# Row indices for the accumulating home gathers supplied ahead of each lap, with a padded index table and finer low-part splits of the resident weights

A Trainium2 kernel in raw Bass, reviewed for correctness before it was run.

## The reference

~~~python
import numpy as np
import jax
import jax.numpy as jnp
def _softmax(x, axis=-1):
    return jax.nn.softmax(x, axis=axis)
def _gelu(x):
    return jax.nn.gelu(x, approximate=True)
def _silu(x):
    return jax.nn.silu(x)
def _sigmoid(x):
    return jax.nn.sigmoid(x)
def _layernorm(x, axis=-1, eps=1e-05):
    m = jnp.mean(x, axis=axis, keepdims=True)
    v = jnp.var(x, axis=axis, keepdims=True)
    return (x - m) / jnp.sqrt(v + eps)
def _scatter_add(tgt, idx, src, axis=0):
    return tgt.at[idx].add(src)
def _segment_sum(src, seg, n):
    return jax.ops.segment_sum(src, seg, n)
kernel_name = 'mk_rec_standalone_d1_rec_r8_f955ca'
def setup_inputs(seed: int=0):
    np.random.seed(seed)
    _w = jnp.asarray
    def _rec_inputs():
        import jax
        import jax.numpy as jnp
        _rk = jax.random.key(seed)
        r_user_rep = -0.000928989 + 1.00043 * jax.random.normal(jax.random.fold_in(_rk, 1), (512, 512), jnp.float32)
        r_indices = jnp.stack([jax.random.randint(jax.random.fold_in(jax.random.fold_in(_rk, 2), 0), (512,), 55, 99965, jnp.int32), jax.random.randint(jax.random.fold_in(jax.random.fold_in(_rk, 2), 1), (512,), 48, 12496, jnp.int32), jax.random.randint(jax.random.fold_in(jax.random.fold_in(_rk, 2), 2), (512,), 45, 99915, jnp.int32), jax.random.randint(jax.random.fold_in(jax.random.fold_in(_rk, 2), 3), (512,), 60, 99946, jnp.int32), jax.random.randint(jax.random.fold_in(jax.random.fold_in(_rk, 2), 4), (512,), 7, 99948, jnp.int32), jax.random.randint(jax.random.fold_in(jax.random.fold_in(_rk, 2), 5), (512,), 33, 99999, jnp.int32), jax.random.randint(jax.random.fold_in(jax.random.fold_in(_rk, 2), 6), (512,), 75, 99987, jnp.int32), jax.random.randint(jax.random.fold_in(jax.random.fold_in(_rk, 2), 7), (512,), 20, 99950, jnp.int32), jax.random.randint(jax.random.fold_in(jax.random.fold_in(_rk, 2), 8), (512,), 14, 99970, jnp.int32), jax.random.randint(jax.random.fold_in(jax.random.fold_in(_rk, 2), 9), (512,), 36, 99989, jnp.int32), jax.random.randint(jax.random.fold_in(jax.random.fold_in(_rk, 2), 10), (512,), 4, 99993, jnp.int32), jax.random.randint(jax.random.fold_in(jax.random.fold_in(_rk, 2), 11), (512,), 56, 99973, jnp.int32), jax.random.randint(jax.random.fold_in(jax.random.fold_in(_rk, 2), 12), (512,), 15, 99974, jnp.int32), jax.random.randint(jax.random.fold_in(jax.random.fold_in(_rk, 2), 13), (512,), 97, 99986, jnp.int32), jax.random.randint(jax.random.fold_in(jax.random.fold_in(_rk, 2), 14), (512,), 23, 99998, jnp.int32), jax.random.randint(jax.random.fold_in(jax.random.fold_in(_rk, 2), 15), (512,), 57, 99994, jnp.int32), jax.random.randint(jax.random.fold_in(jax.random.fold_in(_rk, 2), 16), (512,), 6, 12495, jnp.int32), jax.random.randint(jax.random.fold_in(jax.random.fold_in(_rk, 2), 17), (512,), 1, 12469, jnp.int32), jax.random.randint(jax.random.fold_in(jax.random.fold_in(_rk, 2), 18), (512,), 24, 99879, jnp.int32), jax.random.randint(jax.random.fold_in(jax.random.fold_in(_rk, 2), 19), (512,), 200, 99973, jnp.int32), jax.random.randint(jax.random.fold_in(jax.random.fold_in(_rk, 2), 20), (512,), 89, 12495, jnp.int32), jax.random.randint(jax.random.fold_in(jax.random.fold_in(_rk, 2), 21), (512,), 68, 99881, jnp.int32), jax.random.randint(jax.random.fold_in(jax.random.fold_in(_rk, 2), 22), (512,), 2, 99901, jnp.int32), jax.random.randint(jax.random.fold_in(jax.random.fold_in(_rk, 2), 23), (512,), 74, 12479, jnp.int32), jax.random.randint(jax.random.fold_in(jax.random.fold_in(_rk, 2), 24), (512,), 53, 99950, jnp.int32), jax.random.randint(jax.random.fold_in(jax.random.fold_in(_rk, 2), 25), (512,), 69, 99982, jnp.int32), jax.random.randint(jax.random.fold_in(jax.random.fold_in(_rk, 2), 26), (512,), 175, 99910, jnp.int32), jax.random.randint(jax.random.fold_in(jax.random.fold_in(_rk, 2), 27), (512,), 135, 99953, jnp.int32), jax.random.randint(jax.random.fold_in(jax.random.fold_in(_rk, 2), 28), (512,), 19, 99994, jnp.int32), jax.random.randint(jax.random.fold_in(jax.random.fold_in(_rk, 2), 29), (512,), 122, 99955, jnp.int32), jax.random.randint(jax.random.fold_in(jax.random.fold_in(_rk, 2), 30), (512,), 8, 99927, jnp.int32), jax.random.randint(jax.random.fold_in(jax.random.fold_in(_rk, 2), 31), (512,), 13, 99979, jnp.int32), jax.random.randint(jax.random.fold_in(jax.random.fold_in(_rk, 2), 32), (512,), 120, 99930, jnp.int32), jax.random.randint(jax.random.fold_in(jax.random.fold_in(_rk, 2), 33), (512,), 5, 99972, jnp.int32), jax.random.randint(jax.random.fold_in(jax.random.fold_in(_rk, 2), 34), (512,), 81, 99879, jnp.int32), jax.random.randint(jax.random.fold_in(jax.random.fold_in(_rk, 2), 35), (512,), 2, 99958, jnp.int32), jax.random.randint(jax.random.fold_in(jax.random.fold_in(_rk, 2), 36), (512,), 2, 99998, jnp.int32), jax.random.randint(jax.random.fold_in(jax.random.fold_in(_rk, 2), 37), (512,), 57, 99983, jnp.int32), jax.random.randint(jax.random.fold_in(jax.random.fold_in(_rk, 2), 38), (512,), 63, 99987, jnp.int32), jax.random.randint(jax.random.fold_in(jax.random.fold_in(_rk, 2), 39), (512,), 35, 99956, jnp.int32), jax.random.randint(jax.random.fold_in(jax.random.fold_in(_rk, 2), 40), (512,), 1, 12490, jnp.int32), jax.random.randint(jax.random.fold_in(jax.random.fold_in(_rk, 2), 41), (512,), 27, 99969, jnp.int32), jax.random.randint(jax.random.fold_in(jax.random.fold_in(_rk, 2), 42), (512,), 0, 12495, jnp.int32), jax.random.randint(jax.random.fold_in(jax.random.fold_in(_rk, 2), 43), (512,), 25, 99926, jnp.int32), jax.random.randint(jax.random.fold_in(jax.random.fold_in(_rk, 2), 44), (512,), 28, 99839, jnp.int32), jax.random.randint(jax.random.fold_in(jax.random.fold_in(_rk, 2), 45), (512,), 5, 99986, jnp.int32), jax.random.randint(jax.random.fold_in(jax.random.fold_in(_rk, 2), 46), (512,), 20, 99986, jnp.int32), jax.random.randint(jax.random.fold_in(jax.random.fold_in(_rk, 2), 47), (512,), 4, 99981, jnp.int32), jax.random.randint(jax.random.fold_in(jax.random.fold_in(_rk, 2), 48), (512,), 55, 99954, jnp.int32), jax.random.randint(jax.random.fold_in(jax.random.fold_in(_rk, 2), 49), (512,), 21, 99978, jnp.int32)], axis=1)
        return (r_user_rep, r_indices)
    r_user_rep, r_indices = _rec_inputs()
    def _L0_rec_setup():
        import jax, jax.numpy as jnp
        import numpy as np
        key = jax.random.key(seed)
        ks = jax.random.split(key, 6)
        B, K, V, H = (256, 50, 12500, 512)
        return {'user_rep': jax.random.normal(ks[0], (B, H), dtype=jnp.float32), 'indices': jax.random.randint(ks[1], (B, K), 0, V, dtype=jnp.int64), 'item_embeddings': jax.random.normal(ks[2], (V, H), dtype=jnp.float32), 'W_fuse': jax.random.normal(ks[3], (2 * H, H), dtype=jnp.float32) * (1.0 / np.sqrt(2 * H)), 'b_fuse': jnp.zeros((H,), dtype=jnp.float32), 'W_proj': jax.random.normal(ks[4], (H, V), dtype=jnp.float32) * (1.0 / np.sqrt(H)), 'b_proj': jnp.zeros((V,), dtype=jnp.float32)}
    _L0_rec_all = _L0_rec_setup()
    _L0_rec_in = {k: v for k, v in _L0_rec_all.items() if k in ('item_embeddings', 'W_fuse', 'b_fuse', 'W_proj', 'b_proj')}
    del _L0_rec_all
    return {'r_user_rep': r_user_rep, 'r_indices': r_indices, 'L0_rec_item_embeddings': _L0_rec_in['item_embeddings'], 'L0_rec_W_fuse': _L0_rec_in['W_fuse'], 'L0_rec_b_fuse': _L0_rec_in['b_fuse'], 'L0_rec_W_proj': _L0_rec_in['W_proj'], 'L0_rec_b_proj': _L0_rec_in['b_proj']}
def reference(r_user_rep, r_indices, L0_rec_item_embeddings, L0_rec_W_fuse, L0_rec_b_fuse, L0_rec_W_proj, L0_rec_b_proj):
    import jax
    import jax.numpy as jnp
    def _L0_rec_ref(user_rep, indices, item_embeddings, W_fuse, b_fuse, W_proj, b_proj):
        import jax, jax.numpy as jnp
        import numpy as np
        retrieved = jnp.mean(item_embeddings[indices], axis=1)
        fused_input = jnp.concatenate([user_rep, retrieved], axis=1)
        fused_rep = fused_input @ W_fuse + b_fuse
        logits = fused_rep @ W_proj + b_proj
        return logits
    y = _L0_rec_ref(r_user_rep, r_indices, L0_rec_item_embeddings, L0_rec_W_fuse, L0_rec_b_fuse, L0_rec_W_proj, L0_rec_b_proj)
    return y
_drawn_inputs = setup_inputs
def setup_inputs(seed=0):
    import zlib
    import numpy as np
    out = dict(_drawn_inputs(seed))
    spreads = {'L0_rec_b_fuse': (0.0, 0.1), 'L0_rec_b_proj': (0.0, 0.1)}
    factors = {}
    for name, (base, spread) in spreads.items():
        noise = np.random.default_rng([zlib.crc32(name.encode()), seed]).standard_normal(out[name].shape)
        drawn = base * np.exp(spread * noise) if base else spread * noise
        out[name] = jnp.asarray(drawn.astype(out[name].dtype))
    for name, factor in factors.items():
        out[name] = (out[name] * factor).astype(out[name].dtype)
    return out
~~~

## The kernel before

This version passed the check below.

~~~python
from contextlib import ExitStack
import concourse.bass as bass
from concourse import mybir
P = 128
F32 = mybir.dt.float32
F32R = mybir.dt.float32r
I32 = mybir.dt.int32
ALU = mybir.AluOpType
ACT = mybir.ActivationFunctionType
AX_X = mybir.AxisListType.X
TILES = 4
HK = 4
CHUNK = 500
RESIDENT = 8
PASSING = 17
STATIC = PASSING + 1
BASE = STATIC + 1
SORTED = 24
RING = 9
HOME_AT = 8
LAPS_AT = 12
DVE_FIRST = 9
PE_FIRST = PASSING - DVE_FIRST
AHEAD = 5
TURN_EVERY = RESIDENT + 1
HOME_AFTER = 14
OUT_SLOTS = 3
BIAS_SLOTS = 8
LO_ROW = 32
def retrieval_scores(nc, user_t_in, indices, table, w_fuse, b_fuse, last_item, w_proj, b_proj, out):
    H, B = user_t_in.shape
    K = indices.shape[1] // TILES
    V = table.shape[0]
    CHUNKS = V // CHUNK
    LAST = V - 1
    COLUMNS = SORTED + K
    assert B == TILES * P and H == HK * P and V % CHUNK == 0 and (CHUNKS - 1) % RESIDENT == 0
    assert BASE < SORTED < K and AHEAD + 2 * (RESIDENT - 2) == PASSING
    user_dram = user_t_in.rearrange("(k p) n -> k p n", p=P)
    wf_dram = w_fuse.rearrange("(s k p) n -> s p k n", s=2, p=P)
    wp_dram = w_proj.rearrange("(k p) v -> p k v", p=P)
    bp_dram = b_proj.rearrange("(a v) -> a v", a=1)
    out_dram = out.rearrange("(t p) v -> t p v", p=P)
    with ExitStack() as ctx:
        def sb(name, shape, dt=F32):
            return ctx.enter_context(nc.sbuf_tensor(name, shape, dt))
        def sem(name):
            return ctx.enter_context(nc.semaphore(name))
        w_hi = sb("w_hi", [P, RESIDENT, HK, CHUNK], F32R)
        w_lo = sb("w_lo", [P, RESIDENT, HK, CHUNK], F32R)
        w_raw = sb("w_raw", [P, 2, HK, CHUNK])
        f_hi = sb("f_hi", [P, TILES, HK, P], F32R)
        f_lo = sb("f_lo", [P, TILES, HK, P], F32R)
        ring = sb("ring", [P, RING, H])
        home = sb("home", [P, H])
        total = sb("total", [P, H])
        early = sb("early", [P, 2, HK, 512])
        user_t = early[:, 0, :, 0:B]
        wf_user = early[:, 1, :, 0:H]
        bias = early[:, :, :, :].rearrange("p a k n -> p (a k) n")
        wf_ret = sb("wf_ret", [P, HK, H])
        ret_t = sb("ret_t", [P, HK, P])
        out_sb = sb("out_sb", [P, OUT_SLOTS, CHUNK])
        idx = out_sb[:, 0, 0:TILES * K].bitcast(I32)
        key = out_sb[:, 0, TILES * K:2 * TILES * K]
        flags = out_sb[:, 1, 0:TILES * K]
        bias_rows = bias[:, RESIDENT - 1, 0:CHUNK]
        bias_split = f_lo[:, TILES - 1, :, :].rearrange("p k n -> p (k n)")[:, 0:CHUNK]
        bias_pick = f_hi[:, TILES - 1, 0, 0:RESIDENT]
        ones_row = out_sb[0:1, 1, TILES * K:TILES * K + P]
        kept = ([ret_t[:, k, :] for k in range(HK)] + [out_sb[:, 2, j * P:(j + 1) * P] for j in range(3)]
                + [out_sb[:, 1, CHUNK - P:CHUNK]])
        last_rows = sb("last_rows", [P, H])
        ident = sb("ident", [P, P])
        key_left = sb("key_left", [P, 2, K])
        key_sorted = sb("key_sorted", [P, SORTED])
        mask = sb("mask", [P, TILES, SORTED])
        rows = sb("rows", [P, TILES, COLUMNS], I32)
        lap_row = sb("lap_row", [P, 1], I32)
        n_inner = sb("n_inner", [P, TILES])
        most = sb("most", [1, TILES])
        over = sb("over", [1, 2, TILES])
        left = sb("left", [1, TILES])
        taken = sb("taken", [P, 2, TILES])
        laps_i = sb("laps_i", [1, TILES], I32)
        n_left = sb("n_left", [P, TILES])
        bf_col = sb("bf_col", [P, HK])
        banks = [ctx.enter_context(nc.psum_tensor(f"bank{i}", [P, 512], F32)) for i in range(8)]
        fused_ps = banks[0:HK]
        total_ps = banks[4]
        wide_ps = banks[5:8]
        first_ps = wide_ps[2]
        left_ps = wide_ps[1]
        phase2_ps = banks[0:TILES]
        first_idx_landed = sem("first_idx_landed")
        idx_landed = sem("idx_landed")
        user_landed = [sem(f"user_landed{k}") for k in range(HK)]
        wf_user_landed = [sem(f"wf_user_landed{k}") for k in range(HK)]
        wf_ret_landed = sem("wf_ret_landed")
        last_landed = sem("last_landed")
        bf_landed = sem("bf_landed")
        bias_rows_landed = sem("bias_rows_landed")
        bias_hi_ready = sem("bias_hi_ready")
        bias_lo_ready = sem("bias_lo_ready")
        w_landed = [[sem(f"w_landed{e}_{h}") for h in range(2)] for e in range(2)]
        bias_landed = [sem(f"bias_landed{s}") for s in range(BIAS_SLOTS)]
        out_stored = [sem(f"out_stored{s}") for s in range(OUT_SLOTS)]
        slot_landed = [sem(f"slot_landed{p}") for p in range(RING)]
        home_landed = [sem(f"home_landed{t}") for t in range(TILES)]
        lap_row_set = [sem(f"lap_row_set{t}") for t in range(TILES)]
        lap_landed = sem("lap_landed")
        zeroed = sem("zeroed")
        ident_ready = sem("ident_ready")
        ones_ready = sem("ones_ready")
        dve_step = sem("dve_step")
        rows_ready = sem("rows_ready")
        rest_ready = sem("rest_ready")
        counted = sem("counted")
        counts_moved = sem("counts_moved")
        laps_ready = sem("laps_ready")
        left_ready = sem("left_ready")
        left_spread = sem("left_spread")
        n_left_ready = sem("n_left_ready")
        mask_ready = sem("mask_ready")
        kept_ready = sem("kept_ready")
        added = sem("added")
        home_added = sem("home_added")
        last_added = sem("last_added")
        slot_summed = sem("slot_summed")
        user_fused = sem("user_fused")
        ret_turned = sem("ret_turned")
        ret_ready = sem("ret_ready")
        fused = sem("fused")
        f_hi_ready = sem("f_hi_ready")
        f_ready = sem("f_ready")
        hi_ready = sem("hi_ready")
        lo_ready = sem("lo_ready")
        projected = sem("projected")
        evacuated = sem("evacuated")
        first_evacuated = sem("first_evacuated")
        def place(t, i):
            return (PASSING * t + i) % RING
        def slot_uses(t, i):
            return (PASSING * t + i) // RING + 1
        def adds_done(t, i):
            return (DVE_FIRST + PASSING * (t - 1) if t else 0) + i + 1
        def turn_bank(t):
            return wide_ps[(TURN_EVERY * t - 2) % 3] if t else first_ps
        def group_bank(t, c):
            return wide_ps[(TURN_EVERY * t + c + (c == RESIDENT - 1 and t + 1 < TILES)) % 3]
        def group_of(t, c):
            return TILES * c + t if c >= RESIDENT else RESIDENT * t + c
        def wait_evacuated(engine, g):
            if g < RESIDENT:
                engine.wait_ge(first_evacuated, g + 1)
            else:
                engine.wait_ge(evacuated, g - RESIDENT + 1)
        block = ctx.enter_context(nc.Block())
        @block.sync
        def _(sp):
            def load_chunk(c):
                for h in range(2):
                    if c >= 2:
                        sp.wait_ge(lo_ready, 2 * (c - 2) + h + 1)
                    sp.dma_start(w_raw[:, c % 2, 2 * h:2 * h + 2, :],
                                 wp_dram[:, 2 * h:2 * h + 2, c * CHUNK:(c + 1) * CHUNK])\
                      .then_inc(w_landed[c % 2][h], 16)
            def load_bias(c):
                sp.dma_start(bias[:, c % BIAS_SLOTS:c % BIAS_SLOTS + 1, 0:CHUNK],
                             bp_dram[:, c * CHUNK:(c + 1) * CHUNK].unsqueeze(1).to_broadcast([P, 1, CHUNK]))\
                  .then_inc(bias_landed[c % BIAS_SLOTS], 16)
            def store(t, c):
                g = group_of(t, c)
                wait_evacuated(sp, g)
                sp.dma_start(out_dram[t, :, c * CHUNK:(c + 1) * CHUNK], out_sb[:, g % OUT_SLOTS, :])\
                  .then_inc(out_stored[g % OUT_SLOTS], 16)
            sp.dma_start(idx[:, 0:K], indices[:, 0:K]).then_inc(first_idx_landed, 16)
            for k in range(HK):
                sp.dma_start(wf_user[:, k, :], wf_dram[0, :, k, :]).then_inc(wf_user_landed[k], 16)
                if k == 0:
                    sp.dma_start(idx[:, K:TILES * K], indices[:, K:TILES * K]).then_inc(idx_landed, 16)
            sp.dma_start(last_rows[:], last_item.to_broadcast([P, H])).then_inc(last_landed, 16)
            load_chunk(0)
            sp.dma_start(bf_col[:], b_fuse).then_inc(bf_landed, 16)
            load_chunk(1)
            sp.dma_start(wf_ret[:], wf_dram[1]).then_inc(wf_ret_landed, 16)
            sp.wait_ge(user_fused, 1)
            for row in (0, LO_ROW):
                sp.dma_start(bias_rows[row:row + RESIDENT, :],
                             b_proj[0:RESIDENT * CHUNK].rearrange("(c n) -> c n", n=CHUNK))\
                  .then_inc(bias_rows_landed, 16)
            sp.wait_ge(slot_landed[place(0, LAPS_AT)], 16 * slot_uses(0, LAPS_AT))
            load_chunk(2)
            sp.wait_ge(slot_landed[place(0, PASSING - 1)], 16 * slot_uses(0, PASSING - 1))
            for c in range(3, 6):
                load_chunk(c)
            for c in range(RESIDENT):
                if c < 2:
                    load_chunk(c + 6)
                if c < RESIDENT - 1:
                    load_bias(c)
                store(0, c)
            load_bias(RESIDENT - 1)
            for c in range(RESIDENT):
                store(1, c)
                if c < 2:
                    load_chunk(RESIDENT + c)
            for c in range(RESIDENT):
                store(2, c)
            for c in range(RESIDENT):
                store(3, c)
                load_bias(RESIDENT + c)
                if c in (3, 5):
                    load_chunk(RESIDENT + 2 + c // 4)
            for c in range(RESIDENT, CHUNKS):
                for t in range(TILES):
                    store(t, c)
                if c + BIAS_SLOTS < CHUNKS:
                    load_bias(c + BIAS_SLOTS)
                if c + 4 < CHUNKS:
                    load_chunk(c + 4)
            for s in range(OUT_SLOTS):
                sp.wait_ge(out_stored[s], 16 * len(range(s, TILES * CHUNKS, OUT_SLOTS)))
        @block.gpsimd
        def _(pool):
            nc.gpsimd.memset(ident[:], 0.0).then_inc(zeroed, 1)
            nc.gpsimd.memset(ones_row, 1.0).then_inc(ones_ready, 1)
            pool.wait_ge(zeroed, 1)
            nc.gpsimd.affine_select(out=ident[:], in_=ident[:], compare_op=ALU.not_equal, fill=1.0, base=0,
                                    pattern=[[-1, P]], channel_multiplier=1).then_inc(ident_ready, 1)
            def gather(to, column, **how):
                return nc.gpsimd.indirect_dma_start(
                    out=to, out_offset=None, in_=table,
                    in_offset=bass.IndirectOffsetOnAxis(ap=column, axis=0), **how)
            def place_free(t, i):
                q = PASSING * t + i - RING
                if q < 0:
                    return
                u, j = q // PASSING, q % PASSING
                if u == 0 and j == PASSING - 1:
                    pool.wait_ge(ret_turned, 1)
                elif u == 0 and j >= DVE_FIRST:
                    pool.wait_ge(slot_summed, j - DVE_FIRST + 1)
                else:
                    pool.wait_ge(added, adds_done(u, j))
            def gather_home(t):
                if t:
                    pool.wait_ge(home_added, t)
                gather(home[:], rows[:, t, 0:1]).then_inc(home_landed[t], 16)
            def more_laps(t):
                if t == 0:
                    pool.wait_ge(laps_ready, 1)
                pool.wait_ge(rest_ready, t + 1)
                laps = pool.value_load(laps_i[0:1, t:t + 1], min_val=2, max_val=COLUMNS - PASSING)
                with pool.Fori(1, laps) as lap:
                    pool.wait_ge(home_landed[t], lap * 16)
                    pool.sem_inc(lap_landed, 1)
                    nc.gpsimd.tensor_copy(lap_row[:], rows[:, t, bass.ds(lap + PASSING, 1)]).then_inc(lap_row_set[t], 1)
                    pool.wait_ge(lap_row_set[t], lap)
                    pool.sem_inc(lap_landed, 1)
                    gather(home[:], lap_row[:], compute_op=ALU.add).then_inc(home_landed[t], 16)
            for t in range(TILES):
                for i in range(PASSING):
                    if t == 0 and (i == 0 or (i + 1) % 8 == 0):
                        pool.wait_ge(rows_ready, (i + 1) // 8 + 1)
                    elif i == 0:
                        pool.wait_ge(rows_ready, SORTED // 8 + t)
                    if i == HOME_AT:
                        gather_home(t)
                    if i == LAPS_AT:
                        more_laps(t)
                    place_free(t, i)
                    skip = {} if t == 0 and i < RING else {"bounds_check": LAST - 1, "oob_is_err": False}
                    gather(ring[:, place(t, i), :], rows[:, t, i + 1:i + 2], **skip)\
                        .then_inc(slot_landed[place(t, i)], 16)
        @block.scalar
        def _(act):
            for k in range(HK):
                act.dma_start(user_t[:, k, :], user_dram[k]).then_inc(user_landed[k], 16)
            def split_hi(c):
                slot = c % RESIDENT
                for h in range(2):
                    act.wait_ge(w_landed[c % 2][h], 16 * (c // 2) + 16)
                    if c >= RESIDENT and h == 0:
                        act.wait_ge(projected, group_of(TILES - 1, c - RESIDENT) + 1)
                    nc.scalar.copy(w_hi[:, slot, 2 * h:2 * h + 2, :], w_raw[:, c % 2, 2 * h:2 * h + 2, :])\
                      .then_inc(hi_ready, 1)
            def keep(i):
                nc.scalar.activation(kept[i], ident[:], ACT.Copy, scale=mask[:, 0, DVE_FIRST + i + 1:DVE_FIRST + i + 2])\
                  .then_inc(kept_ready, 1)
            def mean(t):
                act.wait_ge(ret_turned, t + 1)
                if t:
                    act.wait_ge(fused, HK * t)
                for k in range(HK):
                    nc.scalar.mul(ret_t[:, k, :], turn_bank(t)[:, k * P:(k + 1) * P], 1.0 / K).then_inc(ret_ready, 1)
            def fused_hi(t):
                for n in range(HK):
                    act.wait_ge(fused, HK * t + n + 1)
                    nc.scalar.activation(f_hi[:, t, n, :], fused_ps[n][:, t * P:(t + 1) * P], ACT.Identity,
                                         bias=bf_col[:, n:n + 1]).then_inc(f_hi_ready, 1)
            def evacuate_first(c):
                act.wait_ge(projected, c + 1)
                if c >= OUT_SLOTS:
                    act.wait_ge(out_stored[c % OUT_SLOTS], 16 * (c // OUT_SLOTS))
                nc.scalar.copy(out_sb[:, c % OUT_SLOTS, :], group_bank(0, c)[:, 0:CHUNK]).then_inc(first_evacuated, 1)
            act.wait_ge(ident_ready, 1)
            act.wait_ge(mask_ready, 1)
            for i in range(PE_FIRST):
                keep(i)
            nc.scalar.copy(bias_pick, ident[:, 0:RESIDENT]).then_inc(bias_hi_ready, 1)
            split_hi(0)
            split_hi(1)
            act.wait_ge(bias_hi_ready, 1)
            nc.scalar.copy(bias_pick[LO_ROW:LO_ROW + RESIDENT, :],
                           ident[LO_ROW:LO_ROW + RESIDENT, LO_ROW:LO_ROW + RESIDENT]).then_inc(bias_hi_ready, 1)
            act.wait_ge(bias_rows_landed, 32)
            nc.scalar.copy(bias_split, bias_rows).then_inc(bias_hi_ready, 1)
            split_hi(2)
            mean(0)
            split_hi(3)
            act.wait_ge(bf_landed, 16)
            fused_hi(0)
            for c in range(RESIDENT):
                if c < 2:
                    split_hi(c + 4)
                if c == RESIDENT - 2:
                    mean(1)
                if c == RESIDENT - 1:
                    fused_hi(1)
                evacuate_first(c)
                if c in (2, 3):
                    split_hi(c + 4)
            for t in range(2, TILES):
                mean(t)
                fused_hi(t)
            for c in range(RESIDENT, CHUNKS):
                split_hi(c)
        @block.vector
        def _(dve):
            steps = [0]
            def then(instruction):
                steps[0] += 1
                instruction.then_inc(dve_step, 1)
                dve.wait_ge(dve_step, steps[0])
            def keys(a, b):
                here, raw = key[:, a:b], idx[:, a:b]
                then(nc.vector.tensor_scalar(here, raw, 0.0, float(V), ALU.is_lt, ALU.mult))
                then(nc.vector.scalar_tensor_tensor(here, raw, float(LAST), here, ALU.min, ALU.add))
                then(nc.vector.tensor_scalar(here, here, 0.0, -1.0, ALU.max, ALU.mult))
            def sort(t):
                src = key[:, t * K:(t + 1) * K]
                for n in range(SORTED // 8):
                    top = key_sorted[:, 8 * n:8 * n + 8]
                    then(nc.vector.max(top, src))
                    if t == 0:
                        nc.vector.tensor_scalar(rows[:, t, 8 * n:8 * n + 8], top, -1.0, None, ALU.mult)\
                          .then_inc(rows_ready, 1)
                    rest = key_left[:, n % 2, :]
                    then(nc.vector.match_replace(out=rest, in_to_replace=top, in_values=src, imm_value=-float(LAST)))
                    src = rest
                if t:
                    nc.vector.tensor_scalar(rows[:, t, 0:SORTED], key_sorted[:], -1.0, None, ALU.mult)\
                      .then_inc(rows_ready, 1)
                nc.vector.tensor_scalar(mask[:, t, :], key_sorted[:], -float(LAST), None, ALU.is_gt)\
                  .then_inc(mask_ready, 1)
                nc.vector.tensor_scalar(rows[:, t, SORTED:COLUMNS], src, -1.0, None, ALU.mult)\
                  .then_inc(rest_ready, 1)
                dve.wait_ge(mask_ready, t + 1)
                dve.wait_ge(rows_ready, SORTED // 8 + t)
                dve.wait_ge(rest_ready, t + 1)
            def count():
                then(nc.vector.tensor_scalar(flags, key[:], -float(LAST), None, ALU.is_gt))
                nc.vector.tensor_reduce(n_inner[:], flags.rearrange("p (t k) -> p t k", k=K), AX_X, ALU.add)\
                  .then_inc(counted, 1)
            def count_columns():
                dve.wait_ge(counts_moved, 1)
                then(nc.vector.tensor_reduce(most[:], first_ps[0:1, :].rearrange("a (t p) -> a t p", p=P), AX_X, ALU.max))
                nc.vector.tensor_scalar(over[:, 0, :], most[:], BASE + 0.5, float(SORTED - BASE), ALU.is_gt, ALU.mult)
                then(nc.vector.tensor_scalar(over[:, 1, :], most[:], SORTED + 0.5, float(K), ALU.is_gt, ALU.mult))
                then(nc.vector.scalar_tensor_tensor(most[:], over[:, 0, :], float(BASE), over[:, 1, :],
                                                    ALU.add, ALU.add))
                nc.vector.tensor_scalar(laps_i[:], most[:], float(PASSING), None, ALU.subtract).then_inc(laps_ready, 1)
                nc.vector.tensor_scalar(left[:], most[:], -1.0, float(K), ALU.mult, ALU.add).then_inc(left_ready, 1)
            def count_left():
                then(nc.vector.tensor_scalar(taken[:, 0, :], n_inner[:], 1.0, None, ALU.max))
                then(nc.vector.scalar_tensor_tensor(taken[:, 1, :], n_inner[:], float(STATIC), taken[:, 0, :],
                                                    ALU.max, ALU.subtract))
                dve.wait_ge(left_spread, 1)
                nc.vector.tensor_tensor(n_left[:], left_ps[:, 0:TILES], taken[:, 1, :], ALU.add).then_inc(n_left_ready, 1)
                dve.wait_ge(n_left_ready, 1)
                dve.wait_ge(last_landed, 16)
            def add(t, i):
                here = ring[:, place(t, i), :]
                dve.wait_ge(slot_landed[place(t, i)], 16 * slot_uses(t, i))
                if t == 0 and i == 0:
                    nc.vector.tensor_scalar(total_ps[:], here, mask[:, 0, 1:2], None, ALU.mult).then_inc(added, 1)
                    return
                if i == 0:
                    dve.wait_ge(last_added, t + 1)
                elif t and i == HOME_AFTER + 1:
                    dve.wait_ge(home_added, t + 1)
                else:
                    dve.wait_ge(added, adds_done(t, i - 1))
                if i == PASSING - 1:
                    dve.wait_ge(ret_turned, t)
                nc.vector.scalar_tensor_tensor(total[:] if i == PASSING - 1 else total_ps[:], here,
                                               mask[:, t, i + 1:i + 2], total_ps[:], ALU.mult, ALU.add).then_inc(added, 1)
            def add_last(t):
                share = n_left[:, t:t + 1]
                if t == 0:
                    dve.wait_ge(added, adds_done(0, DVE_FIRST - 1))
                    nc.vector.scalar_tensor_tensor(total_ps[:], last_rows[:], share, total_ps[:], ALU.mult, ALU.add)\
                      .then_inc(last_added, 1)
                    return
                if t == 1:
                    dve.wait_ge(home_added, 1)
                else:
                    dve.wait_ge(added, adds_done(t - 1, PASSING - 1))
                nc.vector.tensor_scalar(total_ps[:], last_rows[:], share, None, ALU.mult).then_inc(last_added, 1)
            def add_home(t):
                laps = dve.value_load(laps_i[0:1, t:t + 1], min_val=2, max_val=COLUMNS - PASSING)
                if t == 0:
                    dve.wait_ge(last_added, 1)
                else:
                    dve.wait_ge(added, adds_done(t, HOME_AFTER))
                dve.wait_ge(home_landed[t], laps * 16)
                nc.vector.tensor_tensor(total_ps[:] if t else total[:], total_ps[:], home[:], ALU.add).then_inc(home_added, 1)
            def split_lo(c, halves=(0, 1)):
                for h in halves:
                    dve.wait_ge(hi_ready, 2 * c + h + 1)
                    nc.vector.tensor_tensor(w_lo[:, c % RESIDENT, 2 * h:2 * h + 2, :], w_raw[:, c % 2, 2 * h:2 * h + 2, :],
                                            w_hi[:, c % RESIDENT, 2 * h:2 * h + 2, :].bitcast(F32), ALU.subtract)\
                      .then_inc(lo_ready, 1)
            def bias_lo():
                dve.wait_ge(bias_hi_ready, 3)
                nc.vector.tensor_tensor(bias_split[LO_ROW:LO_ROW + RESIDENT, :], bias_rows[LO_ROW:LO_ROW + RESIDENT, :],
                                        bias_split[LO_ROW:LO_ROW + RESIDENT, :].bitcast(F32), ALU.subtract)\
                  .then_inc(bias_lo_ready, 1)
            def fused_lo(t):
                for n in range(HK):
                    dve.wait_ge(f_hi_ready, HK * t + n + 1)
                    nc.vector.scalar_tensor_tensor(f_lo[:, t, n, :], fused_ps[n][:, t * P:(t + 1) * P],
                                                   bf_col[:, n:n + 1], f_hi[:, t, n, :].bitcast(F32),
                                                   ALU.add, ALU.subtract).then_inc(f_ready, 1)
            def evacuate(t, c):
                g = group_of(t, c)
                dve.wait_ge(projected, g + 1)
                if g >= OUT_SLOTS:
                    dve.wait_ge(out_stored[g % OUT_SLOTS], 16 * (g // OUT_SLOTS))
                if c < RESIDENT:
                    ps = group_bank(t, c)
                else:
                    ps = phase2_ps[t]
                if t == (1 if c < RESIDENT else 0):
                    dve.wait_ge(bias_landed[c % BIAS_SLOTS], 16 * (c // BIAS_SLOTS) + 16)
                nc.vector.tensor_tensor(out_sb[:, g % OUT_SLOTS, :], ps[:, 0:CHUNK], bias[:, c % BIAS_SLOTS, 0:CHUNK],
                                        ALU.add).then_inc(evacuated, 1)
            def add_pair(t, i):
                add(t, i)
                add(t, i + 1)
            dve.wait_ge(first_idx_landed, 16)
            keys(0, K)
            sort(0)
            dve.wait_ge(idx_landed, 16)
            keys(K, TILES * K)
            count()
            sort(1)
            for i in range(5):
                add(0, i)
            count_columns()
            add(0, 5)
            add(0, 6)
            split_lo(0, (0,))
            add(0, 7)
            add(0, 8)
            split_lo(0, (1,))
            split_lo(1)
            sort(2)
            count_left()
            add_last(0)
            dve.wait_ge(laps_ready, 1)
            add_home(0)
            bias_lo()
            split_lo(2)
            sort(3)
            add_last(1)
            add(1, 0)
            split_lo(3)
            add(1, 1)
            fused_lo(0)
            add(1, 2)
            add_pair(1, 3)
            for t in range(TILES):
                for c in range(RESIDENT):
                    if t + 1 < TILES and c < RESIDENT - 2:
                        add_pair(t + 1, AHEAD + 2 * c)
                        if AHEAD + 2 * c + 1 == HOME_AFTER:
                            add_home(t + 1)
                    if t == 0 and c in (0, 1, 2, RESIDENT - 2):
                        split_lo(min(c + 4, RESIDENT - 1))
                    if t + 2 < TILES and c >= RESIDENT - 2:
                        if c == RESIDENT - 2:
                            add_last(t + 2)
                        add_pair(t + 2, 2 * (c - RESIDENT + 2))
                    if t == TILES - 1 and 2 <= c < 6:
                        split_lo(RESIDENT + c // 2 - 1, (c % 2,))
                    if c == RESIDENT - 1 and t + 1 < TILES:
                        fused_lo(t + 1)
                    if t:
                        evacuate(t, c)
                if t + 2 < TILES:
                    add(t + 2, 4)
            for c in range(RESIDENT, CHUNKS):
                for t in range(TILES):
                    evacuate(t, c)
                    if c + 2 < CHUNKS and t in (0, 2):
                        split_lo(c + 2, (t // 2,))
        @block.tensor
        def _(pe):
            def user_part(k):
                pe.wait_ge(user_landed[k], 16)
                pe.wait_ge(wf_user_landed[k], 16)
                for n in range(HK):
                    m = nc.tensor.matmul(fused_ps[n][:, :], wf_user[:, k, n * P:(n + 1) * P], user_t[:, k, :],
                                         start=(k == 0), stop=(k == HK - 1))
                return m
            def sum_in(rows_in, taken, first=False, last=False):
                for k in range(HK):
                    m = nc.tensor.matmul(first_ps[:, k * P:(k + 1) * P], rows_in[:, k * P:(k + 1) * P], taken,
                                         start=(first and k == 0), stop=last, skip_group_check=True)
                return m
            def turn_sum(t):
                pe.wait_ge(added, adds_done(t, PASSING - 1))
                wait_evacuated(pe, group_of(t - 1, RESIDENT - 4))
                for k in range(HK):
                    m = nc.tensor.transpose(turn_bank(t)[:, k * P:(k + 1) * P], total[:, k * P:(k + 1) * P], ident[:])
                m.then_inc(ret_turned, 1)
            def fuse(t):
                if t == 0:
                    pe.wait_ge(wf_ret_landed, 16)
                for k in range(HK):
                    pe.wait_ge(ret_ready, HK * t + k + 1)
                    for n in range(HK):
                        m = nc.tensor.matmul(fused_ps[n][:, t * P:(t + 1) * P], wf_ret[:, k, n * P:(n + 1) * P],
                                             ret_t[:, k, :], start=False, stop=(k == HK - 1), skip_group_check=True)
                        if k == HK - 1:
                            m.then_inc(fused, 1)
            def project(t, slot, ps, first=False, halfway=None, begun=False):
                for k in range(HK):
                    if first:
                        pe.wait_ge(f_ready, HK * t + k + 1)
                    if halfway is not None and k == HK // 2:
                        turn_sum(halfway)
                    hi, lo = w_hi[:, bass.ds(slot, 1), k, :], w_lo[:, bass.ds(slot, 1), k, :]
                    for f, w, begin in ((f_hi, hi, k == 0 and not begun), (f_hi, lo, False), (f_lo, hi, False)):
                        m = nc.tensor.matmul(ps[:, 0:CHUNK].unsqueeze(1), f[:, t, k, :], w, start=begin,
                                             stop=(f is f_lo and k == HK - 1))
                m.then_inc(projected, 1)
            def project_resident(t, c, halfway=None):
                g = group_of(t, c)
                if t == 0:
                    pe.wait_ge(lo_ready, 2 * (c + 1))
                if c == RESIDENT - 1 and t + 1 < TILES or t and c == 0:
                    wait_evacuated(pe, g - 2)
                elif g >= 3:
                    wait_evacuated(pe, g - 3)
                if g == 0:
                    pe.wait_ge(bias_lo_ready, 1)
                    pe.wait_ge(n_left_ready, 1)
                if t == 0:
                    nc.tensor.matmul(group_bank(t, c)[:, 0:CHUNK],
                                     bias_pick[:, c:c + 1].to_broadcast([P, P]),
                                     bias_split, start=True, stop=False)
                project(t, c, group_bank(t, c), first=(c == 0), halfway=halfway, begun=(t == 0))
            def sum_slot(i):
                pe.wait_ge(kept_ready, i - DVE_FIRST + 1)
                pe.wait_ge(slot_landed[place(0, i)], 16 * slot_uses(0, i))
                return sum_in(ring[:, place(0, i), :], kept[i - DVE_FIRST], first=(i == DVE_FIRST), last=(i == PASSING - 1))
            user_part(0)
            user_part(1)
            pe.wait_ge(ident_ready, 1)
            pe.wait_ge(counted, 1)
            for t in range(TILES):
                m = nc.tensor.matmul(first_ps[0:1, t * P:(t + 1) * P], n_inner[:, t:t + 1], ident[:],
                                     start=True, stop=True)
            m.then_inc(counts_moved, 1)
            user_part(2)
            user_part(3).then_inc(user_fused, 1)
            pe.wait_ge(ones_ready, 1)
            pe.wait_ge(left_ready, 1)
            nc.tensor.matmul(left_ps[:, 0:TILES], ones_row, left[:], start=True, stop=True).then_inc(left_spread, 1)
            for i in range(DVE_FIRST, PASSING):
                if i == PASSING - 1:
                    pe.wait_ge(home_added, 1)
                    sum_in(total[:], ident[:])
                m = sum_slot(i)
                m.then_inc(slot_summed if i < PASSING - 1 else ret_turned, 1)
            fuse(0)
            for t in range(TILES):
                for c in range(RESIDENT):
                    halfway = t + 1 if c == RESIDENT - 2 and t + 1 < TILES else None
                    project_resident(t, c, halfway)
                    if halfway is not None:
                        fuse(halfway)
            def stream(c, slot):
                pe.wait_ge(lo_ready, 2 * (c + 1))
                for t in range(TILES):
                    pe.wait_ge(evacuated, TILES * c + t - (TILES - 1) - RESIDENT)
                    project(t, slot, phase2_ps[t])
            for base in range(RESIDENT, CHUNKS - 1, RESIDENT):
                with pe.Fori(0, RESIDENT) as j:
                    stream(base + j, j)
            stream(CHUNKS - 1, 0)
def kernel(**inputs):
    import numpy as np
    import concourse.bacc as bacc
    from concourse.bass_utils import run_bass_kernel_spmd
    nc = bacc.Bacc("TRN2", target_bir_lowering=False, num_devices=1, dynamic_dma_scratch_size=8192)
    user, indices, table, w_fuse, b_fuse, w_proj, b_proj = (np.asarray(inputs[name]) for name in (
        "r_user_rep", "r_indices", "L0_rec_item_embeddings", "L0_rec_W_fuse", "L0_rec_b_fuse", "L0_rec_W_proj",
        "L0_rec_b_proj"))
    laid = {
        "user_t": user.T,
        "indices": indices.reshape(TILES, P, -1).transpose(1, 0, 2).reshape(P, -1),
        "item_embeddings": table,
        "w_fuse": w_fuse,
        "b_fuse": b_fuse.reshape(HK, P).T,
        "last_item": table[-1:],
        "w_proj": w_proj,
        "b_proj": b_proj,
    }
    arrays, args = {}, []
    for name, a in laid.items():
        arrays[name] = np.ascontiguousarray(a)
        args.append(nc.dram_tensor(name, a.shape, mybir.dt.from_np(a.dtype), kind="ExternalInput").ap())
    shape = (user.shape[0], w_proj.shape[1])
    args.append(nc.dram_tensor("logits", shape, F32, kind="ExternalOutput").ap())
    retrieval_scores(nc, *args)
    r = run_bass_kernel_spmd(nc, [arrays], core_ids=[0])
    return r.results[0]["logits"]
~~~

## The change

The change takes the index copy out of the path in front of each accumulating gather into `home`. The vector engine writes the first lap's index column for every tile while it sorts, and the Pool engine copies the next lap's column right after it issues a gather. A zeroed extra column in `rows` keeps the last copy in range. The low-part subtraction for resident chunks is also cut into shorter vector instructions, so that each holds the engine for less time.

~~~diff
--- before.py
+++ after.py
@@ -74,10 +74,10 @@
         ident = sb("ident", [P, P])
         key_left = sb("key_left", [P, 2, K])
         key_sorted = sb("key_sorted", [P, SORTED])
         mask = sb("mask", [P, TILES, SORTED])
-        rows = sb("rows", [P, TILES, COLUMNS], I32)
-        lap_row = sb("lap_row", [P, 1], I32)
+        rows = sb("rows", [P, TILES, COLUMNS + 1], I32)
+        lap_row = sb("lap_row", [P, TILES], I32)
         n_inner = sb("n_inner", [P, TILES])
         most = sb("most", [1, TILES])
         over = sb("over", [1, 2, TILES])
         left = sb("left", [1, TILES])
@@ -107,9 +107,10 @@
         out_stored = [sem(f"out_stored{s}") for s in range(OUT_SLOTS)]
         slot_landed = [sem(f"slot_landed{p}") for p in range(RING)]
         home_landed = [sem(f"home_landed{t}") for t in range(TILES)]
         lap_row_set = [sem(f"lap_row_set{t}") for t in range(TILES)]
-        lap_landed = sem("lap_landed")
+        lap_ready = sem("lap_ready")
+        padded = sem("padded")
         zeroed = sem("zeroed")
         ident_ready = sem("ident_ready")
         ones_ready = sem("ones_ready")
         dve_step = sem("dve_step")
@@ -224,8 +225,9 @@
         @block.gpsimd
         def _(pool):
             nc.gpsimd.memset(ident[:], 0.0).then_inc(zeroed, 1)
             nc.gpsimd.memset(ones_row, 1.0).then_inc(ones_ready, 1)
+            nc.gpsimd.memset(rows[:, :, COLUMNS:COLUMNS + 1], 0).then_inc(padded, 1)
             pool.wait_ge(zeroed, 1)
             nc.gpsimd.affine_select(out=ident[:], in_=ident[:], compare_op=ALU.not_equal, fill=1.0, base=0,
                                     pattern=[[-1, P]], channel_multiplier=1).then_inc(ident_ready, 1)
             def gather(to, column, **how):
@@ -251,15 +253,17 @@
                 if t == 0:
                     pool.wait_ge(laps_ready, 1)
                 pool.wait_ge(rest_ready, t + 1)
                 laps = pool.value_load(laps_i[0:1, t:t + 1], min_val=2, max_val=COLUMNS - PASSING)
+                if t == 0:
+                    pool.wait_ge(padded, 1)
                 with pool.Fori(1, laps) as lap:
+                    pool.wait_ge(lap_row_set[t], lap)
                     pool.wait_ge(home_landed[t], lap * 16)
-                    pool.sem_inc(lap_landed, 1)
-                    nc.gpsimd.tensor_copy(lap_row[:], rows[:, t, bass.ds(lap + PASSING, 1)]).then_inc(lap_row_set[t], 1)
-                    pool.wait_ge(lap_row_set[t], lap)
-                    pool.sem_inc(lap_landed, 1)
-                    gather(home[:], lap_row[:], compute_op=ALU.add).then_inc(home_landed[t], 16)
+                    pool.sem_inc(lap_ready, 1)
+                    gather(home[:], lap_row[:, t:t + 1], compute_op=ALU.add).then_inc(home_landed[t], 16)
+                    nc.gpsimd.tensor_copy(lap_row[:, t:t + 1], rows[:, t, bass.ds(lap + STATIC, 1)])\
+                      .then_inc(lap_row_set[t], 1)
             for t in range(TILES):
                 for i in range(PASSING):
                     if t == 0 and (i == 0 or (i + 1) % 8 == 0):
                         pool.wait_ge(rows_ready, (i + 1) // 8 + 1)
@@ -363,8 +367,10 @@
                     nc.vector.tensor_scalar(rows[:, t, 0:SORTED], key_sorted[:], -1.0, None, ALU.mult)\
                       .then_inc(rows_ready, 1)
                 nc.vector.tensor_scalar(mask[:, t, :], key_sorted[:], -float(LAST), None, ALU.is_gt)\
                   .then_inc(mask_ready, 1)
+                nc.vector.tensor_scalar(lap_row[:, t:t + 1], key_sorted[:, STATIC:STATIC + 1], -1.0, None, ALU.mult)\
+                  .then_inc(lap_row_set[t], 1)
                 nc.vector.tensor_scalar(rows[:, t, SORTED:COLUMNS], src, -1.0, None, ALU.mult)\
                   .then_inc(rest_ready, 1)
                 dve.wait_ge(mask_ready, t + 1)
                 dve.wait_ge(rows_ready, SORTED // 8 + t)
@@ -428,11 +434,13 @@
                 nc.vector.tensor_tensor(total_ps[:] if t else total[:], total_ps[:], home[:], ALU.add).then_inc(home_added, 1)
             def split_lo(c, halves=(0, 1)):
                 for h in halves:
                     dve.wait_ge(hi_ready, 2 * c + h + 1)
-                    nc.vector.tensor_tensor(w_lo[:, c % RESIDENT, 2 * h:2 * h + 2, :], w_raw[:, c % 2, 2 * h:2 * h + 2, :],
-                                            w_hi[:, c % RESIDENT, 2 * h:2 * h + 2, :].bitcast(F32), ALU.subtract)\
-                      .then_inc(lo_ready, 1)
+                    step = 1 if c < RESIDENT else 2
+                    for k in range(2 * h, 2 * h + 2, step):
+                        m = nc.vector.tensor_tensor(w_lo[:, c % RESIDENT, k:k + step, :], w_raw[:, c % 2, k:k + step, :],
+                                                    w_hi[:, c % RESIDENT, k:k + step, :].bitcast(F32), ALU.subtract)
+                    m.then_inc(lo_ready, 1)
             def bias_lo():
                 dve.wait_ge(bias_hi_ready, 3)
                 nc.vector.tensor_tensor(bias_split[LO_ROW:LO_ROW + RESIDENT, :], bias_rows[LO_ROW:LO_ROW + RESIDENT, :],
                                         bias_split[LO_ROW:LO_ROW + RESIDENT, :].bitcast(F32), ALU.subtract)\
~~~

## The check

The check is the build for the chip, then a run in the instruction-level simulator with its race detector on. The run must end, and the outputs must be finite and agree with the reference within bounds. The ways it can end:

A. it passes
B. a data race: two accesses to the same memory (SBUF, PSUM or DRAM) that nothing orders, a PSUM bank conflict among them
C. a semaphore race: a wait that different increments can meet, or an increment or clear that is not ordered with a wait and can change what the wait sees
D. deadlock or hang: instructions wait on each other for ever, whether the build finds the cycle, the simulator stops, or the run times out
E. NaN or inf turns up in an output or on the way
F. wrong values: finite, but they differ from the reference by more than the check allows
G. a read of memory that was never written or still holds another tile's data, or an access out of bounds
H. the build refuses the kernel: no space, an operand or instruction that the hardware rules do not allow, or a check of the builder such as low-precision accumulation
I. the chip stops the program with an error

## The review, before the run

**Index arithmetic: safe.** The old lap 1 used `rows[:, t, 18]`. The new lap 1 uses `-key_sorted[:, STATIC]`, the same column 18. The copy in lap L fetches column L + 18, which the old code used in lap L + 1. `laps` is at most 74 - 17 = 57, so the last copy reads column 74, the new padding column. Pool writes it with `memset(rows[:, :, COLUMNS:COLUMNS + 1], 0)` and waits on `padded`. The value from the final copy is never gathered.

**`lap_row_set[t]` counts: safe.** DVE adds one in `sort(t)` and Pool adds one per lap. Lap 1 waits for 1, which only DVE can supply, because Pool's first increment follows that wait. Lap 2 needs DVE's increment and Pool's first. Each increment is waited for before the next one is issued. Two engines raise this semaphore, but in order.

**`home_landed[t]`: unchanged.** The home gather gives 16 and lap L waits for 16·L. DVE still waits for `laps * 16`, so accumulates into `home` stay serial.

**DVE order in `sort`: safe.** The new instruction reads `key_sorted` and has no wait of its own on DVE. The `rest_ready` instruction follows it on the same queue and is waited for before the next sort. The passing version already relies on such a later completion: `over[:, 0, :]` has no semaphore and is covered by the next `then`.

**`rows` and `lap_row` footprints.** DVE writes columns 0 to 73 and Pool's memset writes column 74 of each tile. Nothing orders the memset with DVE's writes for tiles 0 and 1, but the bytes are disjoint. That is safe if accesses are tracked by element rather than by bounding range. Columns of `lap_row` for different tiles are disjoint too.

**`split_lo`: safe.** Resident chunks use two one-row subtractions per half, and the second carries the single `lo_ready` increment. Later chunks have `step` 2 and one instruction. Totals stay at two per chunk, and DVE completes in order.

**Space: safe but tight.** `rows` grows by 16 bytes and `lap_row` by 12 per partition. The listed tensors come to about 220.5 kB, plus 8 kB of DMA scratch, against 229,376 bytes. One more semaphore does not matter.

**Least trusted: reuse of `lap_row[:, t:t + 1]`.** The loop issues `gather(home[:], lap_row[:, t:t + 1], compute_op=ALU.add)` and then at once `tensor_copy(lap_row[:, t:t + 1], ...)`. The gather reads its 128 row numbers from the bytes that the copy overwrites. No wait stands between them. The next `home_landed` wait comes only at the top of the following lap, after the copy. The old loop waited for `home_landed[t] >= lap * 16` before it copied, so the earlier gather had finished with its indices.

The pair occurs even at the smallest count. With `laps` = 2 the body runs once and still issues gather, then copy.

Program order on Pool is a weak defence. The Trainium skill's "GPSIMD Engine Reference" says consecutive Pool instructions are not a barrier between the eight cores. Its "DMA: Bandwidth & Descriptors" says a pair of Q7 cores generates the descriptors. The other cores may therefore replace indices in their own partitions before that pair has read them. If the index read counts as part of the asynchronous DMA, the overlap is wider still.

The kernel elsewhere puts semaphores on pure write-after-read reuse within one engine. `add_last(1)` waits on `home_added` only because `add_home(0)` read `total_ps`. A column per lap parity, with a matching wait, would close the gap.

The defence would be that the indices are consumed synchronously when the gather is issued. No line of the kernel establishes that.

**Numerics, NaN, deadlock.** Arithmetic is unchanged, every index read is written first, and the new waits form no cycle.

Chances: A 0.40, B 0.49, C 0.03, D 0.01, E 0.01, F 0.02, G 0.01, H 0.02, I 0.01.

Forecast: B

## The result

The version failed with a data race.

~~~text
RaceCondition: Single-core race (core 0)
WRITE(lap_row) without proper synchronization with prior op READ(lap_row) that updates home_landed0 to 32, but this WRITE only waited on home_landed0 >= 16.
Prior Instruction I-467 :  PL DMACopy out=[dt.float32@home_set:[[512, 128], [1, 512]]] in=[dt.float32@item_embeddings_set:[[512, 12500], [1, 512]], dt.int32@lap_row_set:[[4, 128], [1, 1]], R[Pool_last_index_465]] queue=qPoolDynamic mode=Copy oob_is_err=True cce_op=AluOpType.add single_packet=False ant_dge_precooked=False  update:S[home_landed0]+=16
Current Instruction I-468 :  PL TensorCopy out=[dt.int32@lap_row_set:[[4, 128], [1, 1]]] in=[dt.int32@rows_set:R[Pool_tmp_473][[300, 128], [1, 1]]]  update:S[lap_row_set0]++1
~~~

## The repair

A later version passed the same check. Against the failing version:

~~~diff
--- before.py
+++ after.py
@@ -18,12 +18,12 @@
 SORTED = 24
 RING = 9
 HOME_AT = 8
-LAPS_AT = 12
+LAPS_AT = 13
 DVE_FIRST = 9
 PE_FIRST = PASSING - DVE_FIRST
 AHEAD = 5
 TURN_EVERY = RESIDENT + 1
-HOME_AFTER = 14
+HOME_AFTER = 12
 OUT_SLOTS = 3
 BIAS_SLOTS = 8
 LO_ROW = 32
@@ -190,7 +190,7 @@
                 sp.dma_start(bias_rows[row:row + RESIDENT, :],
                              b_proj[0:RESIDENT * CHUNK].rearrange("(c n) -> c n", n=CHUNK))\
                   .then_inc(bias_rows_landed, 16)
-            sp.wait_ge(slot_landed[place(0, LAPS_AT)], 16 * slot_uses(0, LAPS_AT))
+            sp.wait_ge(slot_landed[place(0, LAPS_AT - 1)], 16 * slot_uses(0, LAPS_AT - 1))
             load_chunk(2)
             sp.wait_ge(slot_landed[place(0, PASSING - 1)], 16 * slot_uses(0, PASSING - 1))
             for c in range(3, 6):
@@ -254,15 +254,11 @@
                     pool.wait_ge(laps_ready, 1)
                 pool.wait_ge(rest_ready, t + 1)
                 laps = pool.value_load(laps_i[0:1, t:t + 1], min_val=2, max_val=COLUMNS - PASSING)
-                if t == 0:
-                    pool.wait_ge(padded, 1)
                 with pool.Fori(1, laps) as lap:
                     pool.wait_ge(lap_row_set[t], lap)
                     pool.wait_ge(home_landed[t], lap * 16)
                     pool.sem_inc(lap_ready, 1)
                     gather(home[:], lap_row[:, t:t + 1], compute_op=ALU.add).then_inc(home_landed[t], 16)
-                    nc.gpsimd.tensor_copy(lap_row[:, t:t + 1], rows[:, t, bass.ds(lap + STATIC, 1)])\
-                      .then_inc(lap_row_set[t], 1)
             for t in range(TILES):
                 for i in range(PASSING):
                     if t == 0 and (i == 0 or (i + 1) % 8 == 0):
@@ -425,11 +421,17 @@
                     dve.wait_ge(added, adds_done(t - 1, PASSING - 1))
                 nc.vector.tensor_scalar(total_ps[:], last_rows[:], share, None, ALU.mult).then_inc(last_added, 1)
             def add_home(t):
+                if t == 0:
+                    dve.wait_ge(padded, 1)
                 laps = dve.value_load(laps_i[0:1, t:t + 1], min_val=2, max_val=COLUMNS - PASSING)
                 if t == 0:
                     dve.wait_ge(last_added, 1)
                 else:
                     dve.wait_ge(added, adds_done(t, HOME_AFTER))
+                with dve.Fori(1, laps) as lap:
+                    dve.wait_ge(home_landed[t], lap * 16 + 16)
+                    nc.vector.tensor_copy(lap_row[:, t:t + 1], rows[:, t, bass.ds(lap + STATIC, 1)])\
+                      .then_inc(lap_row_set[t], 1)
                 dve.wait_ge(home_landed[t], laps * 16)
                 nc.vector.tensor_tensor(total_ps[:] if t else total[:], total_ps[:], home[:], ALU.add).then_inc(home_added, 1)
             def split_lo(c, halves=(0, 1)):
~~~

## Which parts matter

Each of these was run through the same check:

- only the part of the repair at lines 21 to 21 (from `LAPS_AT = 12`) of the failing version: failed with a data race, as before
- only the part of the repair at lines 26 to 26 (from `HOME_AFTER = 14`) of the failing version: failed with a data race, as before
- only the part of the repair at lines 193 to 193 (from `sp.wait_ge(slot_landed[place(0, LAPS_AT)], 16 * slot_uses(0, LAPS_AT))`) of the failing version: failed with a data race, as before
- only the part of the repair at lines 257 to 258 (from `if t == 0:`) of the failing version: failed with a data race, as before
- only the part of the repair at lines 264 to 265 (from `nc.gpsimd.tensor_copy(lap_row[:, t:t + 1], rows[:, t, bass.ds(lap + ST`) of the failing version: passed the check
- only the part of the repair at lines 428 to 433 (from `laps = dve.value_load(laps_i[0:1, t:t + 1], min_val=2, max_val=COLUMNS`) of the failing version: failed with a data race, as before

## Why

**The fault.** The loop in `more_laps` runs these two lines one after the other, with nothing between them:

`gather(home[:], lap_row[:, t:t + 1], compute_op=ALU.add).then_inc(home_landed[t], 16)`
`nc.gpsimd.tensor_copy(lap_row[:, t:t + 1], rows[:, t, bass.ds(lap + STATIC, 1)])`

The gather is an asynchronous DMA that takes its row numbers from `lap_row[:, t:t + 1]`. The copy overwrites the same 128 words. Only the gather's own completion, counted on `home_landed[t]`, shows that it has finished with them.

**The arithmetic.** The tool names `home_landed0`, so t is 0. `gather_home(0)` brings that semaphore to 16. Trip `lap` = 1 waits for `lap * 16` = 16 and issues the accumulating gather, which brings it to 32. The copy of the same trip has no wait of its own, so the strongest value behind it is 16. That is the message: the prior READ "updates home_landed0 to 32, but this WRITE only waited on home_landed0 >= 16". Both instructions are marked `PL`, and the tool did not accept program order on Pool as ordering. The version before the change waited for `home_landed[t]` above its copy, so there the preceding gather had already landed.

**What removes it.** The runs of parts decide. Deleting the Pool `tensor_copy` and its increment passed alone. Every other part alone failed as before, because that copy was still there.

**Silenced or cured.** Deletion alone fits the check's input but is no general repair. Without the copy, `lap_row_set[t]` receives one increment, from `sort(t)`. A second trip would wait for 2 for ever. Since that run ended, no tile made a second trip, so `laps` was 2 for all four tiles. If a user has more than `BASE` row numbers below `LAST`, deletion alone should hang (not run).

The full repair supplies the copy elsewhere. In `add_home`, DVE trip `lap` waits for `dve.wait_ge(home_landed[t], lap * 16 + 16)`, which is the landing of that lap's gather. It then writes `lap_row` and raises `lap_row_set[t]` to `lap + 1`. Pool's next trip waits for that value before it gathers. Both directions are ordered, so this is a cure by the code. Second and later trips are not shown by any run above.

**The remaining lines.**
- The `padded` wait moves from Pool to DVE with the reader of the padding column.
- `LAPS_AT = 13` and `HOME_AFTER = 12` do not touch the race. They matter to the DVE loop when a tile needs several laps. In code order, Pool's `more_laps(t)` stands before the gather for `i` = `LAPS_AT`. For later tiles, DVE's `add(t, HOME_AFTER)` stands before `add_home(t)`. With the old 12 and 14, Pool would sit in trip 2 waiting for DVE's copy. DVE would wait for the gather for `i` = 12, which Pool had not issued. With 13 and 12, the gathers for `i` = 0 to 12 are issued first. That hang is derived from the code and not run.
- `LAPS_AT - 1` in the sync block keeps that wait on the gather for `i` = 12, as before.

**Not settled.** No run shows whether the overwritten indices would have changed a value.

## On a chip

It could do harm: the copy may replace some partitions' row numbers before the gather has read them, and those partitions would then add the next column's table row, which is wrong wherever the two columns differ. This rests on the Trainium skill's "GPSIMD Engine Reference", which says that consecutive Pool instructions are no barrier between the Q7 cores, and on its "DMA: Bandwidth & Descriptors", which has a pair of those cores generate the descriptors. Nothing shown measures when the gather reads its indices, so whether and how often it would go wrong is open.

## The review in hindsight

The review was right in letter and place. The deciding step was to set the gather against the copy and look for a wait: "No wait stands between them. The next `home_landed` wait comes only at the top of the following lap, after the copy." It confirmed this by comparing with the old loop, which waited before it copied. It also saw that "the pair occurs even at the smallest count", which is the case the check ran.

It left 0.40 on a pass, resting on the possibility that the indices are consumed synchronously at issue. It noted itself that no line establishes this. The gather's only completion signal in the code is `home_landed[t]`, and that is the semaphore the tool tied the read of `lap_row` to.

Its suggested repair, a column per lap parity with a matching wait, is not run. By the counts it would hold: the wait for `lap * 16` at the top of a trip covers the gather of the trip before, which used the other column.

## What to carry to other kernels

When a buffer refill is moved from before an asynchronous gather to just after it, find the wait that shows the gather has finished reading its index column; issue order on one engine was not accepted here. Compare the semaphore value that the reader produces with the highest value the overwriting instruction has waited for. When deleting an instruction makes a check pass, count the increments it supplied: the check may simply never take the trip that needs them.
